# A change to a kernel

A Trainium2 kernel in raw Bass. Each change is traced through the code before it is run; then its result is given, and at the end why.

## The inputs

From the reference program:

~~~python
kernel_name = 'mk_dlrm_tower_d1_rec_r8_0fd68d'
~~~

The reference program's inputs, by name, type and shape:

~~~text
dense_ctx: float32 [512, 16]
ids: int32 [512, 32]
tbl_0: float32 [1000, 64]
tbl_1: float32 [1000, 64]
tbl_2: float32 [1000, 64]
tbl_3: float32 [12500, 64]
tbl_4: float32 [125000, 64]
tbl_5: float32 [12500, 64]
tbl_6: float32 [12500, 64]
tbl_7: float32 [1250, 64]
tbl_8: float32 [12500, 64]
tbl_9: float32 [12500, 64]
tbl_10: float32 [12500, 64]
tbl_11: float32 [12500, 64]
tbl_12: float32 [12500, 64]
tbl_13: float32 [12500, 64]
tbl_14: float32 [125000, 64]
tbl_15: float32 [1000, 64]
tbl_16: float32 [1000, 64]
tbl_17: float32 [12500, 64]
tbl_18: float32 [1250, 64]
tbl_19: float32 [12500, 64]
tbl_20: float32 [1250, 64]
tbl_21: float32 [12500, 64]
tbl_22: float32 [12500, 64]
tbl_23: float32 [1250, 64]
tbl_24: float32 [12500, 64]
tbl_25: float32 [1000, 64]
tbl_26: float32 [1000, 64]
tbl_27: float32 [1000, 64]
tbl_28: float32 [1000, 64]
tbl_29: float32 [1000, 64]
tbl_30: float32 [12500, 64]
tbl_31: float32 [12500, 64]
W_top1: float32 [512, 512]
b_top1: float32 [512]
W_top2: float32 [512, 256]
b_top2: float32 [256]
W_top3: float32 [256, 1]
L0_rec_kernel: float32 [64, 496, 64]
~~~

## The kernel

This version passes the check below.

~~~python
import concourse.bass as bass
from concourse import mybir
from contextlib import ExitStack
F32 = mybir.dt.float32
F32R = mybir.dt.float32r
I32 = mybir.dt.int32
MULT = mybir.AluOpType.mult
ADD = mybir.AluOpType.add
SUB = mybir.AluOpType.subtract
NOT_EQUAL = mybir.AluOpType.not_equal
COPY = mybir.ActivationFunctionType.Copy
RELU = mybir.ActivationFunctionType.Relu
P = 128
FEATURES, EMB, BATCH = 32, 64, 512
BTILES = BATCH // P
COUPLES = FEATURES // 2
TILES = [(j, m) for j in range(1, FEATURES) for m in range((j + 1) // 2)]
NTILES = len(TILES)
ROUND = 4
ROUNDS = NTILES // ROUND
CHUNK = 16
CHUNKS = NTILES // CHUNK
CHUNK_ROUNDS = CHUNK // ROUND
BLOCK_ROUNDS = P // (2 * ROUND)
BLOCKS = ROUNDS // BLOCK_ROUNDS
STRIP = 32
PAIRS = FEATURES * (FEATURES - 1) // 2
DENSE = 16
H1, H2 = 512, 256
H1T, H2T = H1 // P, H2 // P
X_SLOTS = 3
M_SLOTS = 3
K_SLOTS = 3
PROD_SLOTS = 5
BIL_SLOTS = 3
def first_tile(couple):
    return couple * couple
def couple_round(couple):
    if couple == 0:
        return 0
    start, end = first_tile(couple - 1), first_tile(couple)
    return min(end // ROUND, max(-(-start // ROUND) + 1, (end - 12) // ROUND))
def chunk_round(q):
    return max(0, CHUNK_ROUNDS * q - 5)
def high_round(q):
    return max(0, chunk_round(q) - 3)
def z_row(tile, second):
    r = tile // ROUND
    return r // BLOCK_ROUNDS, STRIP * (tile % ROUND) + 2 * (r % BLOCK_ROUNDS) + second
def build(nc, ids, tables, kpairs, dense_rows, w1, b1, w2, b2, w3, out):
    couples_at, chunks_at, high_at = {}, {}, {}
    for k in range(COUPLES):
        couples_at.setdefault(couple_round(k), []).append(k)
    for q in range(CHUNKS):
        chunks_at.setdefault(chunk_round(q), []).append(q)
        high_at.setdefault(high_round(q), []).append(q)
    ctx = ExitStack()
    with ctx:
        def sb(name, shape, dt=F32):
            return ctx.enter_context(nc.sbuf_tensor(name, shape, dt))
        def sem(name):
            return ctx.enter_context(nc.semaphore(name))
        ids_sb = sb("ids_sb", [P, BTILES, FEATURES], I32)
        x_rows = sb("x_rows", [P, X_SLOTS, BTILES, 2 * EMB])
        ident = sb("ident", [P, P])
        x_t = sb("x_t", [P, COUPLES, BATCH])
        x_split = sb("x_split", [P, 2, 2, BATCH], F32R)
        moving = sb("moving", [P, M_SLOTS, 2, 2, BATCH], F32R)
        k_raw = sb("k_raw", [P, 2, CHUNK // 2 * P])
        k_split = sb("k_split", [P, 2, 2, CHUNK // 2 * P], F32R)
        k_st = sb("k_st", [P, K_SLOTS, CHUNK, P], F32R)
        prod = sb("prod", [P, PROD_SLOTS, 2, BATCH])
        pick = sb("pick", [P, 2 * STRIP - 2])
        z_t = sb("z_t", [P, BLOCKS, BATCH])
        dense_sb = sb("dense_sb", [P, BLOCKS, BATCH])
        w1_sb = sb("w1_sb", [P, BLOCKS, H1])
        b1_sb = sb("b1_sb", [P, H1T])
        w2_sb = sb("w2_sb", [P, H1T, H2])
        b2_sb = sb("b2_sb", [P, H2T])
        w3_sb = sb("w3_sb", [P, H2T])
        h1_t = sb("h1_t", [P, H1T, BATCH])
        h2_t = sb("h2_t", [P, H2T, BATCH])
        y_sb = sb("y_sb", [1, BATCH])
        bil = ctx.enter_context(nc.psum_tensor("bil", [P, BIL_SLOTS, 2, BATCH], F32))
        z_ps = ctx.enter_context(nc.psum_tensor("z_ps", [P, BATCH], F32))
        t_ps = ctx.enter_context(nc.psum_tensor("t_ps", [P, BATCH], F32))
        ids_in = sem("ids_in")
        weights_in = sem("weights_in")
        zeroed = sem("zeroed")
        pick_zeroed = sem("pick_zeroed")
        ident_ready = sem("ident_ready")
        pick_ready = sem("pick_ready")
        gathered = [sem(f"gathered{i}") for i in range(X_SLOTS)]
        transposed = sem("transposed")
        x_high = sem("x_high")
        x_ready = sem("x_ready")
        x_low = sem("x_low")
        moving_ready = sem("moving_ready")
        k_in = [sem(f"k_in{i}") for i in range(2)]
        k_high = sem("k_high")
        k_low = sem("k_low")
        k_placed = [sem(f"k_placed{i}") for i in range(K_SLOTS)]
        bil_done = sem("bil_done")
        prod_done = sem("prod_done")
        summed = sem("summed")
        z_copied = sem("z_copied")
        h1_sum = sem("h1_sum")
        h1_ready = sem("h1_ready")
        h2_sum = sem("h2_sum")
        h2_ready = sem("h2_ready")
        y_sum = sem("y_sum")
        y_ready = sem("y_ready")
        y_out = sem("y_out")
        block = ctx.enter_context(nc.Block())
        @block.gpsimd
        def _(pool):
            pool.wait_ge(zeroed, 1)
            nc.gpsimd.affine_select(out=ident[:, :], in_=ident[:, :], compare_op=NOT_EQUAL, fill=1.0,
                                    base=0, pattern=[[-1, P]], channel_multiplier=1).then_inc(ident_ready, 1)
            pool.wait_ge(ids_in, 16)
            for k in range(COUPLES):
                if k >= X_SLOTS:
                    pool.wait_ge(transposed, k - X_SLOTS + 1)
                for half in range(2):
                    for c in range(BTILES):
                        nc.gpsimd.indirect_dma_start(
                            x_rows[:, k % X_SLOTS, c, half * EMB:(half + 1) * EMB], None, tables[2 * k + half],
                            bass.IndirectOffsetOnAxis(ap=ids_sb[:, c, 2 * k + half:2 * k + half + 1], axis=0),
                        ).then_inc(gathered[k % X_SLOTS], 16)
        @block.sync
        def _(sp):
            sp.dma_start(ids_sb[:, :, :], ids).then_inc(ids_in, 16)
            for q in range(2):
                sp.dma_start(k_raw[:, q, :], kpairs[q, :, :]).then_inc(k_in[q], 16)
            for dst, src in ((dense_sb[:, :, :], dense_rows), (w1_sb[:, :, :], w1),
                             (b1_sb[:, :], b1), (w2_sb[:, :, :], w2), (b2_sb[:, :], b2), (w3_sb[:, :], w3)):
                sp.dma_start(dst, src).then_inc(weights_in, 16)
            half = CHUNK // 2
            for q in range(CHUNKS):
                sp.wait_ge(k_high, q + 1)
                sp.wait_ge(k_low, q + 1)
                if q + 2 < CHUNKS:
                    sp.dma_start(k_raw[:, q % 2, :], kpairs[q + 2, :, :]).then_inc(k_in[q % 2], 16)
                if q >= K_SLOTS:
                    sp.wait_ge(bil_done, (q - K_SLOTS + 1) * CHUNK // 2)
                for tiles in range(2):
                    for part in range(2):
                        sp.dma_start(
                            k_st[part * EMB:(part + 1) * EMB, q % K_SLOTS, tiles * half:(tiles + 1) * half, :].bitcast(F32),
                            k_split[tiles * EMB:(tiles + 1) * EMB, q % 2, part, :].bitcast(F32).rearrange(
                                "p (t n) -> p t n", t=half),
                        ).then_inc(k_placed[q % K_SLOTS], 16)
            sp.wait_ge(y_ready, 1)
            sp.dma_start(out, y_sb[:, :]).then_inc(y_out, 16)
            sp.wait_ge(y_out, 16)
        @block.scalar
        def _(act):
            def split_k(q):
                act.wait_ge(k_in[q % 2], 16 * (q // 2 + 1))
                if q >= 2:
                    act.wait_ge(k_placed[(q - 2) % K_SLOTS], 64 * ((q - 2) // K_SLOTS + 1))
                nc.scalar.activation(k_split[:, q % 2, 0, :], k_raw[:, q % 2, :], COPY).then_inc(k_high, 1)
            def prepare_x(k):
                act.wait_ge(transposed, k + 1)
                s = k % 2
                if k >= 2:
                    act.wait_ge(x_low, k - 1)
                nc.scalar.activation(x_split[:, s, 0, :], t_ps[:, :], COPY).then_inc(x_high, 1)
                if k >= M_SLOTS:
                    act.wait_ge(bil_done, (first_tile(k - M_SLOTS + 1) - 1) // 2 + 1)
                for feature in range(2):
                    rows = slice(feature * EMB, (feature + 1) * EMB)
                    for part in range(2):
                        if part == 0:
                            act.wait_ge(x_high, k + 1)
                        else:
                            act.wait_ge(x_low, k + 1)
                        for copy in range(2):
                            last = nc.scalar.activation(
                                moving[copy * EMB:(copy + 1) * EMB, k % M_SLOTS, feature, part, :],
                                x_split[rows, s, part, :].bitcast(F32), COPY)
                    last.then_inc(moving_ready, 1)
                    if feature == 0:
                        nc.scalar.activation(x_t[:, k, :], t_ps[:, :], COPY).then_inc(x_ready, 1)
            for r in range(ROUNDS):
                for q in high_at.get(r, []):
                    split_k(q)
                for k in couples_at.get(r, []):
                    prepare_x(k)
            act.wait_ge(weights_in, 16 * 6)
            for n in range(H1T):
                act.wait_ge(h1_sum, n + 1)
                nc.scalar.activation(h1_t[:, n, :], bil[:, n // 2, n % 2, :], RELU,
                                     bias=b1_sb[:, n:n + 1]).then_inc(h1_ready, 1)
            for n in range(H2T):
                act.wait_ge(h2_sum, n + 1)
                nc.scalar.activation(h2_t[:, n, :], bil[:, 2, n, :], RELU, bias=b2_sb[:, n:n + 1]).then_inc(h2_ready, 1)
            act.wait_ge(y_sum, 1)
            nc.scalar.activation(y_sb[:, :], t_ps[0:1, :], COPY).then_inc(y_ready, 1)
        @block.vector
        def _(dve):
            nc.vector.memset(ident[:, :], 0.0).then_inc(zeroed, 1)
            nc.vector.memset(pick[:, :], 0.0).then_inc(pick_zeroed, 1)
            dve.wait_ge(pick_zeroed, 1)
            nc.vector.memset(pick[0:EMB, STRIP - 2:STRIP - 1], 1.0)
            nc.vector.memset(pick[EMB:P, STRIP - 1:STRIP], 1.0).then_inc(pick_ready, 1)
            def split_k(q):
                dve.wait_ge(k_high, q + 1)
                nc.vector.tensor_tensor(k_split[:, q % 2, 1, :], k_raw[:, q % 2, :],
                                        k_split[:, q % 2, 0, :].bitcast(F32), SUB).then_inc(k_low, 1)
            def split_x(k):
                s = k % 2
                dve.wait_ge(x_high, k + 1)
                if k >= 2:
                    dve.wait_ge(moving_ready, 2 * (k - 1))
                nc.vector.tensor_tensor(x_split[:, s, 1, :], t_ps[:, :],
                                        x_split[:, s, 0, :].bitcast(F32), SUB).then_inc(x_low, 1)
            starts = {first_tile(m + 1) - 1 for m in range(COUPLES)}
            def multiply(g):
                dve.wait_ge(bil_done, g + 1)
                if g >= PROD_SLOTS:
                    dve.wait_ge(summed, (g - PROD_SLOTS) // 2 + 1)
                if 2 * g in starts or 2 * g + 1 in starts:
                    dve.wait_ge(x_ready, max(TILES[2 * g][1], TILES[2 * g + 1][1]) + 1)
                ma, mb = TILES[2 * g][1], TILES[2 * g + 1][1]
                if mb == ma + 1:
                    nc.vector.tensor_tensor(prod[:, g % PROD_SLOTS, :, :], bil[:, g % BIL_SLOTS, :, :],
                                            x_t[:, ma:ma + 2, :], MULT).then_inc(prod_done, 1)
                else:
                    nc.vector.tensor_tensor(prod[:, g % PROD_SLOTS, 0, :], bil[:, g % BIL_SLOTS, 0, :],
                                            x_t[:, ma, :], MULT)
                    nc.vector.tensor_tensor(prod[:, g % PROD_SLOTS, 1, :], bil[:, g % BIL_SLOTS, 1, :],
                                            x_t[:, mb, :], MULT).then_inc(prod_done, 1)
            def finish_block(g):
                dve.wait_ge(summed, BLOCK_ROUNDS * (g + 1))
                if g == 0:
                    dve.wait_ge(weights_in, 16 * 6)
                nc.vector.tensor_tensor(z_t[:, g, :], z_ps[:, :], dense_sb[:, g, :], ADD).then_inc(z_copied, 1)
            for r in range(ROUNDS):
                for q in chunks_at.get(r, []):
                    split_k(q)
                early = [k for k in couples_at.get(r, []) if first_tile(k) // ROUND <= r]
                for k in early:
                    split_x(k)
                multiply(2 * r)
                if r % BLOCK_ROUNDS == 1 and r > 1:
                    finish_block(r // BLOCK_ROUNDS - 1)
                for k in couples_at.get(r, []):
                    if k not in early:
                        split_x(k)
                multiply(2 * r + 1)
            finish_block(BLOCKS - 1)
        @block.tensor
        def _(pe):
            def transpose(k):
                slot = k % X_SLOTS
                pe.wait_ge(gathered[slot], 16 * 2 * BTILES * (k // X_SLOTS + 1))
                if k >= 1:
                    pe.wait_ge(x_ready, k)
                    pe.wait_ge(x_low, k)
                for c in range(BTILES):
                    last = nc.tensor.transpose(t_ps[:, c * P:(c + 1) * P], x_rows[:, slot, c, :], ident[:, :])
                last.then_inc(transposed, 1)
            def contract(g):
                if g >= BIL_SLOTS:
                    pe.wait_ge(prod_done, g - BIL_SLOTS + 1)
                for t in range(2):
                    tile = 2 * g + t
                    j = TILES[tile][0]
                    for part in range(2):
                        last = nc.tensor.matmul(
                            bil[:, g % BIL_SLOTS, t, :], k_st[:, tile // CHUNK % K_SLOTS, tile % CHUNK, :],
                            moving[:, j // 2 % M_SLOTS, j % 2, part, :], start=(part == 0), stop=(part == 1))
                last.then_inc(bil_done, 1)
            def sum_round(r):
                g, s = r // BLOCK_ROUNDS, r % BLOCK_ROUNDS
                pe.wait_ge(prod_done, 2 * r + 2)
                if s == 0 and g >= 1:
                    pe.wait_ge(z_copied, g)
                for c in range(ROUND):
                    last = nc.tensor.matmul(
                        z_ps[c * STRIP:(c + 1) * STRIP, :],
                        pick[:, STRIP - 2 - 2 * s:2 * STRIP - 2 - 2 * s],
                        prod[:, (2 * r + c // 2) % PROD_SLOTS, c % 2, :],
                        start=(s == 0), stop=(s == BLOCK_ROUNDS - 1), tile_position=(0, c * STRIP))
                last.then_inc(summed, 1)
            pe.wait_ge(ident_ready, 1)
            pe.wait_ge(pick_ready, 1)
            ready = 0
            for r in range(ROUNDS):
                for k in couples_at.get(r, []):
                    transpose(k)
                if r % CHUNK_ROUNDS == 0:
                    q = r // CHUNK_ROUNDS
                    pe.wait_ge(k_placed[q % K_SLOTS], 64 * (q // K_SLOTS + 1))
                for g in (2 * r, 2 * r + 1):
                    need = max(TILES[2 * g][0], TILES[2 * g + 1][0]) + 1
                    if need > ready:
                        pe.wait_ge(moving_ready, need)
                        ready = need
                    contract(g)
                if r >= 1:
                    sum_round(r - 1)
            sum_round(ROUNDS - 1)
            pe.wait_ge(weights_in, 16 * 6)
            pe.wait_ge(z_copied, BLOCKS - 1)
            for n in range(H1T):
                cols = slice(n * P, (n + 1) * P)
                for g in range(BLOCKS - 1):
                    nc.tensor.matmul(bil[:, n // 2, n % 2, :], w1_sb[:, g, cols], z_t[:, g, :],
                                     start=(g == 0), stop=False)
            pe.wait_ge(z_copied, BLOCKS)
            for n in range(H1T):
                nc.tensor.matmul(bil[:, n // 2, n % 2, :], w1_sb[:, BLOCKS - 1, n * P:(n + 1) * P],
                                 z_t[:, BLOCKS - 1, :], start=False, stop=True).then_inc(h1_sum, 1)
            for n in range(H1T):
                pe.wait_ge(h1_ready, n + 1)
                for m in range(H2T):
                    last = nc.tensor.matmul(bil[:, 2, m, :], w2_sb[:, n, m * P:(m + 1) * P], h1_t[:, n, :],
                                            start=(n == 0), stop=(n == H1T - 1))
                    if n == H1T - 1:
                        last.then_inc(h2_sum, 1)
            for m in range(H2T):
                pe.wait_ge(h2_ready, m + 1)
                last = nc.tensor.matmul(t_ps[0:1, :], w3_sb[:, m:m + 1], h2_t[:, m, :],
                                        start=(m == 0), stop=(m == H2T - 1))
            last.then_inc(y_sum, 1)
def kernel(**inputs):
    import numpy as np
    import concourse.bacc as bacc
    from concourse.bass_utils import run_bass_kernel_spmd
    first, second = np.triu_indices(FEATURES, k=1)
    pair_of = {(int(i), int(j)): n for n, (i, j) in enumerate(zip(first, second))}
    order = [pair_of.get((2 * m + h, j), PAIRS) for j, m in TILES for h in range(2)]
    weight = np.asarray(inputs["L0_rec_kernel"])
    padded = np.concatenate([weight, np.zeros((EMB, 1, EMB), weight.dtype)], axis=1)[:, order, :]
    kpairs = padded.reshape(EMB, CHUNKS, 2, CHUNK // 2 * P).transpose(1, 2, 0, 3).reshape(
        CHUNKS, P, CHUNK // 2 * P)
    w1 = np.asarray(inputs["W_top1"])
    row_of = np.full((BLOCKS, P), PAIRS)
    for t, (j, m) in enumerate(TILES):
        for h in range(2):
            row_of[z_row(t, h)] = pair_of.get((2 * m + h, j), PAIRS)
    dense_of = np.full((BLOCKS, P), DENSE)
    paddings = [z_row(t, 1) for t, (j, m) in enumerate(TILES) if 2 * m + 1 == j]
    for d, at in enumerate(paddings):
        row_of[at], dense_of[at] = PAIRS + d, d
    w1_rows = w1[row_of]
    dense = np.asarray(inputs["dense_ctx"]).T
    dense_rows = np.concatenate([dense, np.zeros((1, BATCH), dense.dtype)], axis=0)[dense_of]
    ids = np.asarray(inputs["ids"]).reshape(BTILES, P, FEATURES).transpose(1, 0, 2)
    arrays = {
        "ids": ids,
        **{f"tbl_{n}": np.asarray(inputs[f"tbl_{n}"]) for n in range(FEATURES)},
        "kpairs": kpairs,
        "dense_rows": dense_rows.transpose(1, 0, 2),
        "w1": w1_rows.transpose(1, 0, 2),
        "b1": np.asarray(inputs["b_top1"]).reshape(H1T, P).T,
        "w2": np.asarray(inputs["W_top2"]).reshape(H1T, P, H2).transpose(1, 0, 2),
        "b2": np.asarray(inputs["b_top2"]).reshape(H2T, P).T,
        "w3": np.asarray(inputs["W_top3"]).reshape(H2T, P).T,
    }
    nc = bacc.Bacc("TRN2", target_bir_lowering=False, num_devices=1)
    aps = {}
    for name in list(arrays):
        array = np.ascontiguousarray(arrays.pop(name))
        arrays[name + "_dram"] = array
        aps[name] = nc.dram_tensor(name + "_dram", array.shape, mybir.dt.from_np(array.dtype),
                                   kind="ExternalInput").ap()
    out = nc.dram_tensor("out_dram", (BATCH, 1), F32, kind="ExternalOutput").ap()
    build(nc, aps["ids"], [aps[f"tbl_{n}"] for n in range(FEATURES)], aps["kpairs"], aps["dense_rows"], aps["w1"], aps["b1"], aps["w2"], aps["b2"], aps["w3"], out.rearrange("b o -> o b"))
    result = run_bass_kernel_spmd(nc, [arrays], core_ids=[0])
    return result.results[0]["out_dram"]
~~~

## The check

Each version is built for the chip and then run in the instruction-level simulator with its race detector on. The run must end, and the outputs must be finite and agree with the reference within bounds. A version can fail by a data race, a semaphore race, a deadlock, NaN or inf, wrong values, a read of memory that it has not written, or a refusal by the build. The simulator fills memory that was never written with NaN and refuses most reads of bytes that still belong to an earlier tile. The race detector takes semaphore waits and drains, with what follows from them, as order. Queue order serves between TensorE's matmuls and transposes, except in the row-tile case below; on another engine it does not order a compute instruction's write after an earlier compute instruction's read, whatever the distance. It also counts as data races, when nothing orders them, two engines on one PSUM bank and 32-partition quadrant, reads included; two matmuls from different row tiles of one tiling mode into one bank and quadrant; and two Pool instructions in which different Q7 cores both read or both write the same 16 partitions, the cores being counted from each operand's start partition. A wait on an engine's compute instruction covers its earlier compute instructions. Most reads of SBUF or PSUM bytes last written under another tensor's name are refused, padding included.

## Change 1, to the kernel above

~~~diff
--- before.py
+++ after.py
@@ -7,6 +7,7 @@
 MULT = mybir.AluOpType.mult
 ADD = mybir.AluOpType.add
 SUB = mybir.AluOpType.subtract
+IS_EQUAL = mybir.AluOpType.is_equal
 NOT_EQUAL = mybir.AluOpType.not_equal
 COPY = mybir.ActivationFunctionType.Copy
 RELU = mybir.ActivationFunctionType.Relu
@@ -14,6 +15,16 @@
 FEATURES, EMB, BATCH = 32, 64, 512
 BTILES = BATCH // P
 COUPLES = FEATURES // 2
+TABLE_ROWS = (1000, 1000, 1000, 12500, 125000, 12500, 12500, 1250, 12500, 12500, 12500, 12500, 12500, 12500,
+              125000, 1000, 1000, 12500, 1250, 12500, 1250, 12500, 12500, 1250, 12500, 1000, 1000, 1000, 1000,
+              1000, 12500, 12500)
+HOT = 6
+HOT_ROWS = 1000
+HOT_CHUNKS = 8
+HOT_PARTS = HOT_ROWS // HOT_CHUNKS
+HOT_COUPLES = HOT // 2
+ORDER = [n for n in range(FEATURES) if TABLE_ROWS[n] == HOT_ROWS][:HOT]
+ORDER += [n for n in range(FEATURES) if n not in ORDER]
 TILES = [(j, m) for j in range(1, FEATURES) for m in range((j + 1) // 2)]
 NTILES = len(TILES)
 ROUND = 4
@@ -30,8 +41,9 @@
 H1T, H2T = H1 // P, H2 // P
 X_SLOTS = 3
 M_SLOTS = 3
+HOT_SLOTS = 4
 K_SLOTS = 3
-PROD_SLOTS = 5
+PROD_SLOTS = 4
 BIL_SLOTS = 3
 def first_tile(couple):
     return couple * couple
@@ -43,11 +55,11 @@
 def chunk_round(q):
     return max(0, CHUNK_ROUNDS * q - 5)
 def high_round(q):
-    return max(0, chunk_round(q) - 3)
+    return max(q > 1, chunk_round(q) - 3)
 def z_row(tile, second):
     r = tile // ROUND
     return r // BLOCK_ROUNDS, STRIP * (tile % ROUND) + 2 * (r % BLOCK_ROUNDS) + second
-def build(nc, ids, tables, kpairs, dense_rows, w1, b1, w2, b2, w3, out):
+def build(nc, ids, ids_hot, tables, kpairs, dense_rows, w1, b1, w2, b2, w3, out):
     couples_at, chunks_at, high_at = {}, {}, {}
     for k in range(COUPLES):
         couples_at.setdefault(couple_round(k), []).append(k)
@@ -62,6 +74,9 @@
             return ctx.enter_context(nc.semaphore(name))
         ids_sb = sb("ids_sb", [P, BTILES, FEATURES], I32)
         x_rows = sb("x_rows", [P, X_SLOTS, BTILES, 2 * EMB])
+        hot_row = sb("hot_row", [P, HOT_CHUNKS])
+        hot_table = sb("hot_table", [P, 2, HOT_CHUNKS, 2, EMB], F32R)
+        one_hot = sb("one_hot", [P, HOT_SLOTS, BATCH], F32R)
         ident = sb("ident", [P, P])
         x_t = sb("x_t", [P, COUPLES, BATCH])
         x_split = sb("x_split", [P, 2, 2, BATCH], F32R)
@@ -78,9 +93,11 @@
         w2_sb = sb("w2_sb", [P, H1T, H2])
         b2_sb = sb("b2_sb", [P, H2T])
         w3_sb = sb("w3_sb", [P, H2T])
-        h1_t = sb("h1_t", [P, H1T, BATCH])
-        h2_t = sb("h2_t", [P, H2T, BATCH])
         y_sb = sb("y_sb", [1, BATCH])
+        hot_ids = z_t[:, 0:2, :].bitcast(I32)
+        hot_raw = z_t[:, 2:4, :].rearrange("p s (c e) -> p s c e", e=EMB)
+        h2_t = prod[:, 0, :, :]
+        h1_t = prod[:, 1:3, :, :].rearrange("p a b n -> p (a b) n")
         bil = ctx.enter_context(nc.psum_tensor("bil", [P, BIL_SLOTS, 2, BATCH], F32))
         z_ps = ctx.enter_context(nc.psum_tensor("z_ps", [P, BATCH], F32))
         t_ps = ctx.enter_context(nc.psum_tensor("t_ps", [P, BATCH], F32))
@@ -91,6 +108,14 @@
         ident_ready = sem("ident_ready")
         pick_ready = sem("pick_ready")
         gathered = [sem(f"gathered{i}") for i in range(X_SLOTS)]
+        rows_numbered = sem("rows_numbered")
+        hot_in = [sem(f"hot_in{i}") for i in range(2)]
+        hot_high = sem("hot_high")
+        hot_low = sem("hot_low")
+        hot_made = sem("hot_made")
+        hot_used = sem("hot_used")
+        hot_moved = sem("hot_moved")
+        hot_added = sem("hot_added")
         transposed = sem("transposed")
         x_high = sem("x_high")
         x_ready = sem("x_ready")
@@ -117,26 +142,41 @@
             pool.wait_ge(zeroed, 1)
             nc.gpsimd.affine_select(out=ident[:, :], in_=ident[:, :], compare_op=NOT_EQUAL, fill=1.0,
                                     base=0, pattern=[[-1, P]], channel_multiplier=1).then_inc(ident_ready, 1)
+            nc.gpsimd.iota(hot_row[0:HOT_PARTS, :], pattern=[[1, HOT_CHUNKS]], base=0,
+                           channel_multiplier=HOT_CHUNKS,
+                           allow_small_or_imprecise_dtypes=True).then_inc(rows_numbered, 1)
             pool.wait_ge(ids_in, 16)
-            for k in range(COUPLES):
-                if k >= X_SLOTS:
-                    pool.wait_ge(transposed, k - X_SLOTS + 1)
+            for k in range(HOT_COUPLES, COUPLES):
+                n = k - HOT_COUPLES
+                if n >= X_SLOTS:
+                    pool.wait_ge(transposed, n - X_SLOTS + 1)
                 for half in range(2):
                     for c in range(BTILES):
                         nc.gpsimd.indirect_dma_start(
-                            x_rows[:, k % X_SLOTS, c, half * EMB:(half + 1) * EMB], None, tables[2 * k + half],
+                            x_rows[:, n % X_SLOTS, c, half * EMB:(half + 1) * EMB], None, tables[2 * k + half],
                             bass.IndirectOffsetOnAxis(ap=ids_sb[:, c, 2 * k + half:2 * k + half + 1], axis=0),
-                        ).then_inc(gathered[k % X_SLOTS], 16)
+                        ).then_inc(gathered[n % X_SLOTS], 16)
         @block.sync
         def _(sp):
             sp.dma_start(ids_sb[:, :, :], ids).then_inc(ids_in, 16)
-            for q in range(2):
-                sp.dma_start(k_raw[:, q, :], kpairs[q, :, :]).then_inc(k_in[q], 16)
+            def load_hot(f):
+                sp.dma_start(hot_ids[0:HOT_PARTS, f % 2, :],
+                             ids_hot[f:f + 1, :].broadcast_to([HOT_PARTS, BATCH])).then_inc(hot_in[f % 2], 16)
+                sp.dma_start(hot_raw[0:HOT_PARTS, f % 2, :, :],
+                             tables[f].rearrange("(p c) e -> p c e", c=HOT_CHUNKS)).then_inc(hot_in[f % 2], 16)
+            load_hot(0)
+            sp.dma_start(k_raw[:, 0, :], kpairs[0, :, :]).then_inc(k_in[0], 16)
+            load_hot(1)
+            sp.dma_start(k_raw[:, 1, :], kpairs[1, :, :]).then_inc(k_in[1], 16)
             for dst, src in ((dense_sb[:, :, :], dense_rows), (w1_sb[:, :, :], w1),
                              (b1_sb[:, :], b1), (w2_sb[:, :, :], w2), (b2_sb[:, :], b2), (w3_sb[:, :], w3)):
                 sp.dma_start(dst, src).then_inc(weights_in, 16)
             half = CHUNK // 2
             for q in range(CHUNKS):
+                for f in range(2 * q + 2, min(2 * q + 4, HOT)):
+                    sp.wait_ge(hot_low, f - 1)
+                    sp.wait_ge(hot_made, HOT_CHUNKS * (f - 1))
+                    load_hot(f)
                 sp.wait_ge(k_high, q + 1)
                 sp.wait_ge(k_low, q + 1)
                 if q + 2 < CHUNKS:
@@ -160,21 +200,39 @@
                 if q >= 2:
                     act.wait_ge(k_placed[(q - 2) % K_SLOTS], 64 * ((q - 2) // K_SLOTS + 1))
                 nc.scalar.activation(k_split[:, q % 2, 0, :], k_raw[:, q % 2, :], COPY).then_inc(k_high, 1)
-            def prepare_x(k):
-                act.wait_ge(transposed, k + 1)
-                s = k % 2
-                if k >= 2:
-                    act.wait_ge(x_low, k - 1)
-                nc.scalar.activation(x_split[:, s, 0, :], t_ps[:, :], COPY).then_inc(x_high, 1)
+            def split_table(f):
+                act.wait_ge(hot_in[f % 2], 32 * (f // 2 + 1))
+                if f >= 2:
+                    act.wait_ge(hot_used, HOT_CHUNKS * (f - 1))
+                nc.scalar.activation(hot_table[0:HOT_PARTS, f % 2, :, 0, :], hot_raw[0:HOT_PARTS, f % 2, :, :],
+                                     COPY).then_inc(hot_high, 1)
+            def wait_for_slot(k):
                 if k >= M_SLOTS:
                     act.wait_ge(bil_done, (first_tile(k - M_SLOTS + 1) - 1) // 2 + 1)
+            def prepare_hot(f):
+                act.wait_ge(hot_used, HOT_CHUNKS * (f + 1))
+                wait_for_slot(f // 2)
+                for part in range(2):
+                    for copy in range(2):
+                        last = nc.scalar.activation(
+                            moving[copy * EMB:(copy + 1) * EMB, f // 2 % M_SLOTS, f % 2, part, :],
+                            t_ps[part * EMB:(part + 1) * EMB, :], COPY)
+                    last.then_inc(hot_moved if part == 0 else moving_ready, 1)
+            def prepare_x(k):
+                n = k - HOT_COUPLES
+                act.wait_ge(transposed, n + 1)
+                s = n % 2
+                if n >= 2:
+                    act.wait_ge(x_low, n - 1)
+                nc.scalar.activation(x_split[:, s, 0, :], t_ps[:, :], COPY).then_inc(x_high, 1)
+                wait_for_slot(k)
                 for feature in range(2):
                     rows = slice(feature * EMB, (feature + 1) * EMB)
                     for part in range(2):
                         if part == 0:
-                            act.wait_ge(x_high, k + 1)
+                            act.wait_ge(x_high, n + 1)
                         else:
-                            act.wait_ge(x_low, k + 1)
+                            act.wait_ge(x_low, n + 1)
                         for copy in range(2):
                             last = nc.scalar.activation(
                                 moving[copy * EMB:(copy + 1) * EMB, k % M_SLOTS, feature, part, :],
@@ -182,11 +240,19 @@
                     last.then_inc(moving_ready, 1)
                     if feature == 0:
                         nc.scalar.activation(x_t[:, k, :], t_ps[:, :], COPY).then_inc(x_ready, 1)
+            split_table(0)
+            split_table(1)
             for r in range(ROUNDS):
                 for q in high_at.get(r, []):
                     split_k(q)
                 for k in couples_at.get(r, []):
-                    prepare_x(k)
+                    if k >= HOT_COUPLES:
+                        prepare_x(k)
+                        continue
+                    for f in (2 * k, 2 * k + 1):
+                        if f + 2 < HOT:
+                            split_table(f + 2)
+                        prepare_hot(f)
             act.wait_ge(weights_in, 16 * 6)
             for n in range(H1T):
                 act.wait_ge(h1_sum, n + 1)
@@ -208,11 +274,32 @@
                 dve.wait_ge(k_high, q + 1)
                 nc.vector.tensor_tensor(k_split[:, q % 2, 1, :], k_raw[:, q % 2, :],
                                         k_split[:, q % 2, 0, :].bitcast(F32), SUB).then_inc(k_low, 1)
+            def make_hot(f, add):
+                dve.wait_ge(hot_high, f + 1)
+                nc.vector.tensor_tensor(hot_table[0:HOT_PARTS, f % 2, :, 1, :], hot_raw[0:HOT_PARTS, f % 2, :, :],
+                                        hot_table[0:HOT_PARTS, f % 2, :, 0, :].bitcast(F32), SUB).then_inc(hot_low, 1)
+                if f == 0:
+                    dve.wait_ge(rows_numbered, 1)
+                for c in range(HOT_CHUNKS):
+                    if c == HOT_SLOTS and add:
+                        add_hot(f - 1)
+                    made = f * HOT_CHUNKS + c
+                    if made >= HOT_SLOTS:
+                        dve.wait_ge(hot_used, made - HOT_SLOTS + 1)
+                    nc.vector.tensor_scalar(one_hot[0:HOT_PARTS, made % HOT_SLOTS, :], hot_ids[0:HOT_PARTS, f % 2, :],
+                                            hot_row[0:HOT_PARTS, c:c + 1], None, IS_EQUAL).then_inc(hot_made, 1)
+            def add_hot(f):
+                rows = slice(f % 2 * EMB, f % 2 * EMB + EMB)
+                dve.wait_ge(hot_moved, f + 1)
+                nc.vector.tensor_tensor(x_t[rows, f // 2, :], t_ps[EMB:P, :],
+                                        moving[EMB:P, f // 2 % M_SLOTS, f % 2, 0, :].bitcast(F32),
+                                        ADD).then_inc(hot_added, 1)
             def split_x(k):
-                s = k % 2
-                dve.wait_ge(x_high, k + 1)
-                if k >= 2:
-                    dve.wait_ge(moving_ready, 2 * (k - 1))
+                n = k - HOT_COUPLES
+                s = n % 2
+                dve.wait_ge(x_high, n + 1)
+                if n >= 2:
+                    dve.wait_ge(moving_ready, HOT + 2 * (n - 1))
                 nc.vector.tensor_tensor(x_split[:, s, 1, :], t_ps[:, :],
                                         x_split[:, s, 0, :].bitcast(F32), SUB).then_inc(x_low, 1)
             starts = {first_tile(m + 1) - 1 for m in range(COUPLES)}
@@ -221,7 +308,11 @@
                 if g >= PROD_SLOTS:
                     dve.wait_ge(summed, (g - PROD_SLOTS) // 2 + 1)
                 if 2 * g in starts or 2 * g + 1 in starts:
-                    dve.wait_ge(x_ready, max(TILES[2 * g][1], TILES[2 * g + 1][1]) + 1)
+                    m = max(TILES[2 * g][1], TILES[2 * g + 1][1])
+                    if m < HOT_COUPLES:
+                        dve.wait_ge(hot_added, 2 * m + 2)
+                    else:
+                        dve.wait_ge(x_ready, m - HOT_COUPLES + 1)
                 ma, mb = TILES[2 * g][1], TILES[2 * g + 1][1]
                 if mb == ma + 1:
                     nc.vector.tensor_tensor(prod[:, g % PROD_SLOTS, :, :], bil[:, g % BIL_SLOTS, :, :],
@@ -241,23 +332,45 @@
                     split_k(q)
                 early = [k for k in couples_at.get(r, []) if first_tile(k) // ROUND <= r]
                 for k in early:
-                    split_x(k)
+                    if k >= HOT_COUPLES:
+                        split_x(k)
+                hot = [f for k in couples_at.get(r, []) if k < HOT_COUPLES for f in (2 * k, 2 * k + 1)]
+                for n, f in enumerate(hot):
+                    make_hot(f, n > 0)
+                if hot:
+                    add_hot(hot[-1])
                 multiply(2 * r)
                 if r % BLOCK_ROUNDS == 1 and r > 1:
                     finish_block(r // BLOCK_ROUNDS - 1)
                 for k in couples_at.get(r, []):
-                    if k not in early:
+                    if k not in early and k >= HOT_COUPLES:
                         split_x(k)
                 multiply(2 * r + 1)
             finish_block(BLOCKS - 1)
         @block.tensor
         def _(pe):
+            def look_up(f):
+                pe.wait_ge(hot_low, f + 1)
+                if f >= 1:
+                    pe.wait_ge(moving_ready, f)
+                    pe.wait_ge(hot_added, f)
+                for c in range(HOT_CHUNKS):
+                    made = f * HOT_CHUNKS + c
+                    pe.wait_ge(hot_made, made + 1)
+                    nc.tensor.matmul(
+                        t_ps[:, :], hot_table[0:HOT_PARTS, f % 2, c, :, :].rearrange("p a e -> p (a e)"),
+                        one_hot[0:HOT_PARTS, made % HOT_SLOTS, :], start=(c == 0), stop=(c == HOT_CHUNKS - 1),
+                    ).then_inc(hot_used, 1)
             def transpose(k):
-                slot = k % X_SLOTS
-                pe.wait_ge(gathered[slot], 16 * 2 * BTILES * (k // X_SLOTS + 1))
-                if k >= 1:
-                    pe.wait_ge(x_ready, k)
-                    pe.wait_ge(x_low, k)
+                n = k - HOT_COUPLES
+                slot = n % X_SLOTS
+                pe.wait_ge(gathered[slot], 16 * 2 * BTILES * (n // X_SLOTS + 1))
+                if n == 0:
+                    pe.wait_ge(moving_ready, HOT)
+                    pe.wait_ge(hot_added, HOT)
+                else:
+                    pe.wait_ge(x_ready, n)
+                    pe.wait_ge(x_low, n)
                 for c in range(BTILES):
                     last = nc.tensor.transpose(t_ps[:, c * P:(c + 1) * P], x_rows[:, slot, c, :], ident[:, :])
                 last.then_inc(transposed, 1)
@@ -289,7 +402,11 @@
             ready = 0
             for r in range(ROUNDS):
                 for k in couples_at.get(r, []):
-                    transpose(k)
+                    if k < HOT_COUPLES:
+                        look_up(2 * k)
+                        look_up(2 * k + 1)
+                    else:
+                        transpose(k)
                 if r % CHUNK_ROUNDS == 0:
                     q = r // CHUNK_ROUNDS
                     pe.wait_ge(k_placed[q % K_SLOTS], 64 * (q // K_SLOTS + 1))
@@ -330,17 +447,24 @@
     import concourse.bacc as bacc
     from concourse.bass_utils import run_bass_kernel_spmd
     first, second = np.triu_indices(FEATURES, k=1)
-    pair_of = {(int(i), int(j)): n for n, (i, j) in enumerate(zip(first, second))}
-    order = [pair_of.get((2 * m + h, j), PAIRS) for j, m in TILES for h in range(2)]
+    number = {(int(i), int(j)): n for n, (i, j) in enumerate(zip(first, second))}
+    def pair(tile, h):
+        j, m = TILES[tile]
+        if 2 * m + h == j:
+            return PAIRS, False
+        a, b = ORDER[2 * m + h], ORDER[j]
+        return number[min(a, b), max(a, b)], b < a
     weight = np.asarray(inputs["L0_rec_kernel"])
-    padded = np.concatenate([weight, np.zeros((EMB, 1, EMB), weight.dtype)], axis=1)[:, order, :]
+    both = np.concatenate([weight.transpose(1, 0, 2), weight.transpose(1, 2, 0), np.zeros((1, EMB, EMB), weight.dtype)])
+    pairs = [pair(t, h) for t in range(NTILES) for h in range(2)]
+    padded = both[[2 * PAIRS if n == PAIRS else n + PAIRS * turned for n, turned in pairs]].transpose(1, 0, 2)
     kpairs = padded.reshape(EMB, CHUNKS, 2, CHUNK // 2 * P).transpose(1, 2, 0, 3).reshape(
         CHUNKS, P, CHUNK // 2 * P)
     w1 = np.asarray(inputs["W_top1"])
     row_of = np.full((BLOCKS, P), PAIRS)
-    for t, (j, m) in enumerate(TILES):
+    for t in range(NTILES):
         for h in range(2):
-            row_of[z_row(t, h)] = pair_of.get((2 * m + h, j), PAIRS)
+            row_of[z_row(t, h)] = pair(t, h)[0]
     dense_of = np.full((BLOCKS, P), DENSE)
     paddings = [z_row(t, 1) for t, (j, m) in enumerate(TILES) if 2 * m + 1 == j]
     for d, at in enumerate(paddings):
@@ -348,9 +472,10 @@
     w1_rows = w1[row_of]
     dense = np.asarray(inputs["dense_ctx"]).T
     dense_rows = np.concatenate([dense, np.zeros((1, BATCH), dense.dtype)], axis=0)[dense_of]
-    ids = np.asarray(inputs["ids"]).reshape(BTILES, P, FEATURES).transpose(1, 0, 2)
+    ids = np.asarray(inputs["ids"])[:, ORDER]
     arrays = {
-        "ids": ids,
+        "ids": ids.reshape(BTILES, P, FEATURES).transpose(1, 0, 2),
+        "ids_hot": ids[:, :HOT].T,
         **{f"tbl_{n}": np.asarray(inputs[f"tbl_{n}"]) for n in range(FEATURES)},
         "kpairs": kpairs,
         "dense_rows": dense_rows.transpose(1, 0, 2),
@@ -368,6 +493,6 @@
         aps[name] = nc.dram_tensor(name + "_dram", array.shape, mybir.dt.from_np(array.dtype),
                                    kind="ExternalInput").ap()
     out = nc.dram_tensor("out_dram", (BATCH, 1), F32, kind="ExternalOutput").ap()
-    build(nc, aps["ids"], [aps[f"tbl_{n}"] for n in range(FEATURES)], aps["kpairs"], aps["dense_rows"], aps["w1"], aps["b1"], aps["w2"], aps["b2"], aps["w3"], out.rearrange("b o -> o b"))
+    build(nc, aps["ids"], aps["ids_hot"], [aps[f"tbl_{n}"] for n in ORDER], aps["kpairs"], aps["dense_rows"], aps["w1"], aps["b1"], aps["w2"], aps["b2"], aps["w3"], out.rearrange("b o -> o b"))
     result = run_bass_kernel_spmd(nc, [arrays], core_ids=[0])
     return result.results[0]["out_dram"]
~~~

### Trace

1. Hunks in order.
   - Constants: `TABLE_ROWS`, `HOT = 6`, `HOT_CHUNKS = 8`, `HOT_PARTS = 125`, `ORDER`, `HOT_SLOTS = 4`; `PROD_SLOTS` goes from 5 to 4.
   - `high_round`: becomes `max(q > 1, ...)`.
   - Buffers: adds `hot_row`, `hot_table`, `one_hot`. `hot_ids` and `hot_raw` are views of `z_t`; `h1_t` and `h2_t` are views of `prod`.
   - Semaphores: `rows_numbered`, `hot_in[2]`, `hot_high`, `hot_low`, `hot_made`, `hot_used`, `hot_moved`, `hot_added`.
   - Pool: an iota; gathers only for couples 3 to 15, renumbered from 0.
   - SP: `load_hot`, two calls before the loop and the rest in trips q = 0 and 1.
   - ACT: `split_table`, `wait_for_slot`, `prepare_hot`; `prepare_x` is renumbered.
   - DVE: `make_hot`, `add_hot`; a new wait in `multiply`; `split_x` is renumbered.
   - PE: `look_up` into `t_ps`; `transpose` is renumbered.
   - Host: column order, transposed pair weights, `ids_hot`.

2. Space. Added: 32 + 8192 + 8192 = 16416 bytes per partition. Removed: `h1_t` 8192, `h2_t` 4096, one prod slot 4096 = 16384. The growth is 32 bytes. The PSUM layout is unchanged: `bil` 6 banks, `z_ps` 1, `t_ps` 1.

3. Schedule numbers. NTILES = 256, ROUNDS = 64, BLOCKS = 4. Couples 0 and 1 come in round 0, couple 2 in round 1, couple 3 in round 2. `high_round` gives 0, 0, 1, 4 for q = 0 to 3; the booleans hash as 0 and 1, so `high_at.get(r, [])` finds them.

4. Iota and comparison. `hot_row[p, c]` = 8p + c for p < 125, which matches `"(p c) e -> p c e"` with c = 8. The largest value, 999, is exact in fp32. `make_hot(0)` waits for `rows_numbered` before the first read. The selected stationary operand is 125 x 128: high columns land in `t_ps[0:64]`, low ones in `t_ps[64:128]`. Adding both restores the embedding.

5. Could `load_hot(2)` overwrite bytes still being read? It waits for `hot_low` 1 and `hot_made` 8. The first covers DVE's reads of `hot_raw` slot 0 and, through `hot_high` 1, ACT's read. The second covers all eight reads of `hot_ids` slot 0. For f = 5 the values are 4 and 32, covering f = 3. Both DMAs of one load share a semaphore, but only their full sum of 32 is awaited.

6. Can round 0 deadlock? DVE first runs `split_k(0)` and `split_k(1)`, fed by ACT, which has only run `split_table(0)` and `split_table(1)` before. `make_hot(0)` and `look_up(0)` alternate through four slots until `hot_used` is 8. ACT's `split_table(2)` needs `hot_in[0]` at 64, from SP after `hot_made` 8: available. `prepare_hot(0)` runs, so `add_hot(0)` can run inside `make_hot(1)` at c = 4, and `look_up(1)` gets `moving_ready` 1 and `hot_added` 1. `split_table(3)` then gets its load after `hot_made` 16. `split_table(4)` needs SP to reach q = 1, which needs `k_high` 1 and `k_low` 1, both already posted. `split_table(5)` needs `hot_made` 32, which `add_hot(2)` does not block, since `prepare_hot(2)` comes earlier on ACT. No cycle is present.

7. Rewriting `one_hot`: made = 4 waits for `hot_used` 1, made = 47 waits for 44; each covers the matmul four earlier. Rewriting `hot_table` for f = 2 waits for `hot_used` 8; that matmul followed `hot_low` 1, so DVE's read of the high part is covered as well.

8. Next, `t_ps` in the hot path, one bank with three engines using it. PE writes all 128 partitions in `look_up(f)`. ACT waits for `hot_used` 8(f + 1), so its first copy is ordered after the last matmul. ACT then issues four copies: part 0 reads `t_ps[0:64]` twice, part 1 reads `t_ps[64:128]` twice. The increment is `last.then_inc(hot_moved if part == 0 else moving_ready, 1)`, so `hot_moved` rises between part 0 and part 1.

9. DVE in `add_hot(f)` executes `dve.wait_ge(hot_moved, f + 1)` and then reads `t_ps[EMB:P, :]`, partitions 64 to 127. Are ACT's part 1 reads ordered against this read? For f = 0, `hot_moved` = 1 releases DVE just as ACT starts `t_ps[64:128]` for part 1. ACT has no wait between its parts. `hot_added` is awaited only by PE and, in `multiply`, DVE; `moving_ready` is awaited by PE and by `split_x`, never in `add_hot`. So neither side waits for the other.

10. Is a pair of reads harmless here? Both are in one 2 KiB bank and in quadrants 2 and 3. The Trainium skill's PSUM page says that ScalarE and VectorE on the same bank and quadrant at once raise `PSUM_COLLISION`, reads against reads included, with wrong data for the readers. The check counts this pair as a data race. The older path avoids it: in `prepare_x`, ACT's second read of `t_ps` for `x_t` comes after `act.wait_ge(x_low, ...)`, which follows DVE's read. `prepare_hot` has no equivalent.

11. Could other waits order the pair for some f? For f = 0, DVE enters `add_hot(0)` inside `make_hot(1)` at c = 4, having waited for `hot_high` 2 and `hot_used` 8. `hot_high` 2 comes from `split_table(1)`, before `prepare_hot(0)`. For f = 3 `add_hot(3)` is called after the last `make_hot` of round 0, having waited for `hot_used` up to 28; those matmuls followed only `moving_ready` 3, which is the end of `prepare_hot(2)`. The same holds for f = 5. The overlap is unordered for all six features.

12. PE against these readers: `look_up(f)` waits for `moving_ready` f and `hot_added` f; `transpose(3)` waits for 6 of each. Both readers are covered, and ACT's overwrite of `moving` slot 0 by couple 3 follows through `transposed`.

13. Four prod slots. `multiply(g)` waits for `summed` (g - 4)//2 + 1. For g = 4 that is 1, for g = 36 it is 17, which needs `z_copied` 1 from `finish_block(0)` in DVE round 17, already issued. For g = 127 it is 62. No cycle arises, and each wait covers the slot's old reader.

14. Aliases. `finish_block(0)` writes `z_t` slot 0 in round 17, long after `hot_used` 48. `h1_t` and `h2_t` are written after `h1_sum` and `h2_sum`, which follow every `sum_round` on PE. Names stay `z_t` and `prod`.

15. Host: a turned pair uses the transposed weight and the same `w1` row, so the product keeps its value. The real row counts of the tables are in the printed list of inputs and match `TABLE_ROWS`.

16. Forecast: values, space and progress look sound. The fault is the ACT and DVE overlap on `t_ps` partitions 64 to 127, unordered on every schedule and first met at feature 0 in round 0. It should be reported as a PSUM bank conflict, a data race.

Verdict before the run: it fails with a data race (chance of passing: 4 in 100).

### Result

The version failed with a data race.

~~~text
PsumBankConflict: PSUM bank conflict (core 0): DVE READ(t_ps) and the earlier Activation READ(t_ps) both use PSUM bank 7, partitions 64-95, and nothing orders them: the earlier instruction is Activation instruction #9 and engine DVE is only synchronized with Activation instructions through #7.
Prior Instruction I-554 : ACT Activation out=[dt.float32r@moving_set+393728:[[6144, 64], [1, 512]]] in=[dt.float32@t_ps_set+32768:[[512, 64], [1, 512]], 0, 1, 0] func=ActivationFunctionType.Copy  update:S[moving_ready]++1
Current Instruction I-902 : DVE TensorTensor wait:S[hot_moved]>=1 out=[dt.float32@x_t_set:[[8192, 64], [1, 512]]] in=[dt.float32@t_ps_set+32768:[[512, 64], [1, 512]], dt.float32@moving_set+393216:[[6144, 64], [1, 512]]] op=AluOpType.add  update:S[hot_added]++1
~~~

## Trying a fix

Steps 8 to 11 found this: Activation #9, I-554, is feature 0's second part-1 copy; `hot_moved` 1 synchronizes I-902 only through #7. `add_hot` must wait for `moving_ready` f + 1, which follows both part-1 copies; one line mends all six features.

~~~diff
--- before.py
+++ after.py
@@ -291,5 +291,5 @@
             def add_hot(f):
                 rows = slice(f % 2 * EMB, f % 2 * EMB + EMB)
-                dve.wait_ge(hot_moved, f + 1)
+                dve.wait_ge(moving_ready, f + 1)
                 nc.vector.tensor_tensor(x_t[rows, f // 2, :], t_ps[EMB:P, :],
                                         moving[EMB:P, f // 2 % M_SLOTS, f % 2, 0, :].bitcast(F32),
~~~

Each `prepare_hot(f)` raises `moving_ready` once, on its last copy, so count f + 1 covers all four copies, the high part in `moving` included. The next count needs `look_up(f + 1)`, or for f = 5 `transpose(3)`, and each waits for `hot_added` f + 1. ACT reaches the increment without waiting for DVE's addition, so no cycle appears. `hot_moved` merely loses its waiter. The remaining risk is a fault hidden behind the first; host values and alias handling have not been run to the end. Chance of passing: 89 in 100.

The patched version passed the check.

The run confirms that waiting for `moving_ready` f + 1 orders the reads; no second fault shows. It was not run on a chip. The patch cures the fault, giving up only the overlap of the addition with the part 1 copies. "`add_hot` must wait for `moving_ready`" is too strong: raising `hot_moved` on an explicit ACT drain after the last copy would give the same order. `hot_moved` and its increment are now idle and could go.

## Why change 1 failed

The deciding rule, in the check's text and on the Trainium skill's PSUM page, is that two engines on one bank and quadrant conflict, reads against reads included. Before the change, couples 0 to 2 also went through `prepare_x`, whose read for `x_t` waits for `x_low`, after DVE's read. By that page a chip would be harmed whenever the reads overlap: error 1004 and mostly wrong read data.

The trace in hindsight. Step 9 decided it, with step 10 giving the rule and step 11 ruling out an indirect order. Step 11's claim for all six features rests on the code, since the failing run stopped at the first pair. The patched version keeps the 32-byte growth, the four prod slots, the `z_t` and `prod` views, the load waits and the host reordering, and it passed the check. The `hot_added` waits on PE that step 12 names are kept as well. The tables' real row counts raised no failure in the passing run.

To carry over. When a change lets a second engine use a PSUM bank after a semaphore raised midway through another engine's series of accesses, check that the remaining accesses to the same bank and quadrant are ordered too, since even two reads collide.
